# Storing the pairwise dot products with their wrapped columns: a wider SBUF staging tile and one store per partition group

A Trainium2 kernel in raw Bass, reviewed for correctness before it was run.

## The reference

~~~python
import numpy as np
import jax
import jax.numpy as jnp
def _softmax(x, axis=-1):
    return jax.nn.softmax(x, axis=axis)
def _gelu(x):
    return jax.nn.gelu(x, approximate=True)
def _silu(x):
    return jax.nn.silu(x)
def _sigmoid(x):
    return jax.nn.sigmoid(x)
def _layernorm(x, axis=-1, eps=1e-05):
    m = jnp.mean(x, axis=axis, keepdims=True)
    v = jnp.var(x, axis=axis, keepdims=True)
    return (x - m) / jnp.sqrt(v + eps)
def _scatter_add(tgt, idx, src, axis=0):
    return tgt.at[idx].add(src)
def _segment_sum(src, seg, n):
    return jax.ops.segment_sum(src, seg, n)
kernel_name = 'mk_dlrm_tower_d1_rec_r8_270b8a'
def setup_inputs(seed: int=0):
    np.random.seed(seed)
    _w = jnp.asarray
    def _rec_inputs():
        import jax
        import jax.numpy as jnp
        _tk = jax.random.key(seed)
        dense_ctx = jax.random.normal(jax.random.fold_in(_tk, 190), (2048, 16), jnp.float32)
        ids = jnp.stack([jax.random.randint(jax.random.fold_in(_tk, 200 + f), (2048,), 0, v, jnp.int32) for f, v in enumerate([12500, 1250, 1250, 125000, 1250, 1000, 12500, 1250, 1250, 12500, 1250, 1000, 12500, 12500, 1250, 1000, 12500, 1000, 1000, 12500, 1250, 12500, 1250, 1250, 1000, 1000, 1000])], axis=1)
        tbl_0 = 0.05 * jax.random.normal(jax.random.fold_in(_tk, 500 + 0), (12500, 128), jnp.float32)
        tbl_1 = 0.05 * jax.random.normal(jax.random.fold_in(_tk, 500 + 1), (1250, 128), jnp.float32)
        tbl_2 = 0.05 * jax.random.normal(jax.random.fold_in(_tk, 500 + 2), (1250, 128), jnp.float32)
        tbl_3 = 0.05 * jax.random.normal(jax.random.fold_in(_tk, 500 + 3), (125000, 128), jnp.float32)
        tbl_4 = 0.05 * jax.random.normal(jax.random.fold_in(_tk, 500 + 4), (1250, 128), jnp.float32)
        tbl_5 = 0.05 * jax.random.normal(jax.random.fold_in(_tk, 500 + 5), (1000, 128), jnp.float32)
        tbl_6 = 0.05 * jax.random.normal(jax.random.fold_in(_tk, 500 + 6), (12500, 128), jnp.float32)
        tbl_7 = 0.05 * jax.random.normal(jax.random.fold_in(_tk, 500 + 7), (1250, 128), jnp.float32)
        tbl_8 = 0.05 * jax.random.normal(jax.random.fold_in(_tk, 500 + 8), (1250, 128), jnp.float32)
        tbl_9 = 0.05 * jax.random.normal(jax.random.fold_in(_tk, 500 + 9), (12500, 128), jnp.float32)
        tbl_10 = 0.05 * jax.random.normal(jax.random.fold_in(_tk, 500 + 10), (1250, 128), jnp.float32)
        tbl_11 = 0.05 * jax.random.normal(jax.random.fold_in(_tk, 500 + 11), (1000, 128), jnp.float32)
        tbl_12 = 0.05 * jax.random.normal(jax.random.fold_in(_tk, 500 + 12), (12500, 128), jnp.float32)
        tbl_13 = 0.05 * jax.random.normal(jax.random.fold_in(_tk, 500 + 13), (12500, 128), jnp.float32)
        tbl_14 = 0.05 * jax.random.normal(jax.random.fold_in(_tk, 500 + 14), (1250, 128), jnp.float32)
        tbl_15 = 0.05 * jax.random.normal(jax.random.fold_in(_tk, 500 + 15), (1000, 128), jnp.float32)
        tbl_16 = 0.05 * jax.random.normal(jax.random.fold_in(_tk, 500 + 16), (12500, 128), jnp.float32)
        tbl_17 = 0.05 * jax.random.normal(jax.random.fold_in(_tk, 500 + 17), (1000, 128), jnp.float32)
        tbl_18 = 0.05 * jax.random.normal(jax.random.fold_in(_tk, 500 + 18), (1000, 128), jnp.float32)
        tbl_19 = 0.05 * jax.random.normal(jax.random.fold_in(_tk, 500 + 19), (12500, 128), jnp.float32)
        tbl_20 = 0.05 * jax.random.normal(jax.random.fold_in(_tk, 500 + 20), (1250, 128), jnp.float32)
        tbl_21 = 0.05 * jax.random.normal(jax.random.fold_in(_tk, 500 + 21), (12500, 128), jnp.float32)
        tbl_22 = 0.05 * jax.random.normal(jax.random.fold_in(_tk, 500 + 22), (1250, 128), jnp.float32)
        tbl_23 = 0.05 * jax.random.normal(jax.random.fold_in(_tk, 500 + 23), (1250, 128), jnp.float32)
        tbl_24 = 0.05 * jax.random.normal(jax.random.fold_in(_tk, 500 + 24), (1000, 128), jnp.float32)
        tbl_25 = 0.05 * jax.random.normal(jax.random.fold_in(_tk, 500 + 25), (1000, 128), jnp.float32)
        tbl_26 = 0.05 * jax.random.normal(jax.random.fold_in(_tk, 500 + 26), (1000, 128), jnp.float32)
        _rk = jax.random.fold_in(_tk, 7)
        W_top1 = 0.0521996 * jax.random.normal(jax.random.fold_in(_tk, 801), (367, 512), jnp.float32)
        W_top2 = 0.0441942 * jax.random.normal(jax.random.fold_in(_tk, 802), (512, 256), jnp.float32)
        W_top3 = 0.0625 * jax.random.normal(jax.random.fold_in(_tk, 803), (256, 1), jnp.float32)
        b_top1 = jnp.zeros((512,), jnp.float32)
        b_top2 = jnp.zeros((256,), jnp.float32)
        return (dense_ctx, ids, tbl_0, tbl_1, tbl_2, tbl_3, tbl_4, tbl_5, tbl_6, tbl_7, tbl_8, tbl_9, tbl_10, tbl_11, tbl_12, tbl_13, tbl_14, tbl_15, tbl_16, tbl_17, tbl_18, tbl_19, tbl_20, tbl_21, tbl_22, tbl_23, tbl_24, tbl_25, tbl_26, W_top1, b_top1, W_top2, b_top2, W_top3)
    dense_ctx, ids, tbl_0, tbl_1, tbl_2, tbl_3, tbl_4, tbl_5, tbl_6, tbl_7, tbl_8, tbl_9, tbl_10, tbl_11, tbl_12, tbl_13, tbl_14, tbl_15, tbl_16, tbl_17, tbl_18, tbl_19, tbl_20, tbl_21, tbl_22, tbl_23, tbl_24, tbl_25, tbl_26, W_top1, b_top1, W_top2, b_top2, W_top3 = _rec_inputs()
    def _L0_rec_setup():
        import jax, jax.numpy as jnp
        import numpy as np
        def _tri_indices(num_feas):
            return np.array([i * num_feas + j for j in range(1, num_feas) for i in range(j)], dtype=np.int32)
        key = jax.random.key(seed)
        batch, num_feas, embed_dim = (2048, 27, 128)
        inputs = jax.random.normal(key, (batch, num_feas, embed_dim), dtype=jnp.float32)
        return {'inputs': inputs, 'num_feas': num_feas}
    _L0_rec_all = _L0_rec_setup()
    _L0_rec_in = {k: v for k, v in _L0_rec_all.items() if k in ()}
    del _L0_rec_all
    return {'dense_ctx': dense_ctx, 'ids': ids, 'tbl_0': tbl_0, 'tbl_1': tbl_1, 'tbl_2': tbl_2, 'tbl_3': tbl_3, 'tbl_4': tbl_4, 'tbl_5': tbl_5, 'tbl_6': tbl_6, 'tbl_7': tbl_7, 'tbl_8': tbl_8, 'tbl_9': tbl_9, 'tbl_10': tbl_10, 'tbl_11': tbl_11, 'tbl_12': tbl_12, 'tbl_13': tbl_13, 'tbl_14': tbl_14, 'tbl_15': tbl_15, 'tbl_16': tbl_16, 'tbl_17': tbl_17, 'tbl_18': tbl_18, 'tbl_19': tbl_19, 'tbl_20': tbl_20, 'tbl_21': tbl_21, 'tbl_22': tbl_22, 'tbl_23': tbl_23, 'tbl_24': tbl_24, 'tbl_25': tbl_25, 'tbl_26': tbl_26, 'W_top1': W_top1, 'b_top1': b_top1, 'W_top2': W_top2, 'b_top2': b_top2, 'W_top3': W_top3}
def reference(dense_ctx, ids, tbl_0, tbl_1, tbl_2, tbl_3, tbl_4, tbl_5, tbl_6, tbl_7, tbl_8, tbl_9, tbl_10, tbl_11, tbl_12, tbl_13, tbl_14, tbl_15, tbl_16, tbl_17, tbl_18, tbl_19, tbl_20, tbl_21, tbl_22, tbl_23, tbl_24, tbl_25, tbl_26, W_top1, b_top1, W_top2, b_top2, W_top3):
    import jax
    import jax.numpy as jnp
    def _L0_rec_ref(inputs, num_feas):
        import jax, jax.numpy as jnp
        import numpy as np
        def _tri_indices(num_feas):
            return np.array([i * num_feas + j for j in range(1, num_feas) for i in range(j)], dtype=np.int32)
        dot = jnp.einsum('bnd,bmd->bnm', inputs, inputs)
        idx = jnp.asarray(_tri_indices(num_feas))
        flat = dot.reshape(inputs.shape[0], num_feas * num_feas)
        return flat[:, idx]
    e = jnp.stack([tbl_0[ids[:, 0]], tbl_1[ids[:, 1]], tbl_2[ids[:, 2]], tbl_3[ids[:, 3]], tbl_4[ids[:, 4]], tbl_5[ids[:, 5]], tbl_6[ids[:, 6]], tbl_7[ids[:, 7]], tbl_8[ids[:, 8]], tbl_9[ids[:, 9]], tbl_10[ids[:, 10]], tbl_11[ids[:, 11]], tbl_12[ids[:, 12]], tbl_13[ids[:, 13]], tbl_14[ids[:, 14]], tbl_15[ids[:, 15]], tbl_16[ids[:, 16]], tbl_17[ids[:, 17]], tbl_18[ids[:, 18]], tbl_19[ids[:, 19]], tbl_20[ids[:, 20]], tbl_21[ids[:, 21]], tbl_22[ids[:, 22]], tbl_23[ids[:, 23]], tbl_24[ids[:, 24]], tbl_25[ids[:, 25]], tbl_26[ids[:, 26]]], axis=1)
    z = _L0_rec_ref(e, 27)
    z = z.reshape(z.shape[0], -1)
    h = jnp.concatenate([z, dense_ctx], axis=1)
    h = jnp.maximum(h @ W_top1 + b_top1, 0.0)
    h = jnp.maximum(h @ W_top2 + b_top2, 0.0)
    y = h @ W_top3
    return y
_drawn_inputs = setup_inputs
def setup_inputs(seed=0):
    import zlib
    import numpy as np
    out = dict(_drawn_inputs(seed))
    spreads = {'b_top1': (0.0, 0.1), 'b_top2': (0.0, 0.1)}
    factors = {}
    for name, (base, spread) in spreads.items():
        noise = np.random.default_rng([zlib.crc32(name.encode()), seed]).standard_normal(out[name].shape)
        drawn = base * np.exp(spread * noise) if base else spread * noise
        out[name] = jnp.asarray(drawn.astype(out[name].dtype))
    for name, factor in factors.items():
        out[name] = (out[name] * factor).astype(out[name].dtype)
    return out
~~~

## The kernel before

This version passed the check below.

~~~python
import numpy as np
SAMPLES, DIM, FEATURES, DENSE = 2048, 128, 27, 16
TILE, TILES_PER_SLAB = 128, 4
SLAB = TILE * TILES_PER_SLAB
SLABS = SAMPLES // SLAB
GROUPS, GROUP = 4, 32
HALF = GROUP // 2
PICKED_ROWS = {5: 1000, 11: 1000, 15: 1000, 17: 1000, 18: 1000, 24: 1000, 25: 1000, 26: 1000}
PICKED = list(PICKED_ROWS)
GATHERED = [f for f in range(FEATURES) if f not in PICKED]
NP, NG = len(PICKED), len(GATHERED)
ORDER = GATHERED + PICKED
CHUNK = 125
CHUNKS = [PICKED_ROWS[f] // CHUNK for f in PICKED]
FIRST = [sum(CHUNKS[:k]) for k in range(NP)]
ALL = sum(CHUNKS)
SHIFTS = (FEATURES - 1) // 2
WRAPPED = FEATURES + SHIFTS
PARTS = 3
ANCHORS = FEATURES // PARTS
PAIRS = ANCHORS * SHIFTS
DENSE_IN = [8, 8, 0]
PART_ROWS = [PAIRS + d for d in DENSE_IN]
H1, H2 = 512, 256
H1C, H2C = H1 // 128, H2 // 128
PER_BANK = 4
BANKFULS = [GATHERED[a:a + PER_BANK] for a in range(0, NG, PER_BANK)]
NB = len(BANKFULS)
RING = 7
RAW = 2
RAW_SIZE = max(CHUNKS) * DIM
LAST_PIECES = [(0, 2), (2, 3), (3, 4)]
MLP = H1C + H2C + 1
TRIPS = [(s, 0, TILES_PER_SLAB) for s in range(SLABS - 1)] + [(SLABS - 1, a, b) for a, b in LAST_PIECES]
WHOLE = SLABS - 1
TURN, PICK, DOTS, LAYER = range(4)
def turn(tile, *banks):
    return [(TURN, tile, j) for j in banks]
def pick_of(*features):
    return [(PICK, 0, k) for k in features]
def dots_of(tile, *halves):
    return [(DOTS, tile, h) for h in halves]
def layer_of(*results, piece=None):
    return [(LAYER, piece, m) for m in results]
BANKS = range(NB)
BEFORE = -1
FIRST_STEPS = (turn(1, 0, 1) + dots_of(0, 0, 1) + turn(1, 2, 3, 4) + pick_of(0) + dots_of(1, 0, 1) + pick_of(1)
               + turn(2, *BANKS) + pick_of(2) + dots_of(2, 0) + pick_of(3) + dots_of(2, 1) + pick_of(4)
               + turn(3, *BANKS) + pick_of(5, 6) + dots_of(3, 0) + pick_of(7) + dots_of(3, 1))
STEPS = (turn(0, 0, 1) + pick_of(0) + turn(0, 2, 3, 4) + pick_of(1) + dots_of(0, 0, 1) + layer_of(0)
         + turn(1, 0, 1) + layer_of(1) + turn(1, 2, 3, 4) + pick_of(2) + dots_of(1, 0) + pick_of(3) + dots_of(1, 1)
         + turn(2, 0, 1) + layer_of(2) + turn(2, 2, 3, 4) + pick_of(4) + dots_of(2, 0) + layer_of(3) + pick_of(5)
         + dots_of(2, 1)
         + turn(3, 0, 1) + layer_of(4) + turn(3, 2, 3, 4) + pick_of(6) + dots_of(3, 0) + pick_of(7) + dots_of(3, 1)
         + layer_of(5, 6))
LAST_STEPS = (turn(0, *BANKS) + dots_of(0, 0, 1) + layer_of(0, 1)
              + turn(1, 0, 1) + layer_of(2) + turn(1, 2, 3, 4) + layer_of(3) + dots_of(1, 0) + layer_of(4)
              + dots_of(1, 1) + layer_of(5, 6)
              + turn(2, *BANKS) + dots_of(2, 0, 1) + layer_of(0, 1, 2, 3, 4, 5, piece=0)
              + turn(3, *BANKS) + layer_of(6, piece=0) + dots_of(3, 0, 1) + layer_of(*range(MLP), piece=1)
              + layer_of(*range(MLP), piece=2))
EARLY = 2
def first_layer_rows():
    rows = []
    dense = FEATURES * (FEATURES - 1) // 2
    for part in range(PARTS):
        for i in range(part * ANCHORS, (part + 1) * ANCHORS):
            for k in range(1, SHIFTS + 1):
                a, b = sorted((ORDER[i], ORDER[(i + k) % FEATURES]))
                rows.append(b * (b - 1) // 2 + a)
        rows += range(dense, dense + DENSE_IN[part])
        dense += DENSE_IN[part]
    return rows
def dense_by_trip(dense):
    tiles = dense.reshape(SLABS, TILES_PER_SLAB, GROUPS, GROUP, DENSE)
    return np.concatenate([tiles[s, a:b].transpose(3, 1, 0, 2).reshape(DENSE, -1) for s, a, b in TRIPS], axis=1)
def constants():
    ident = np.eye(128, dtype=np.float32)
    row_of = np.concatenate([n * np.arange(CHUNK)[:, None] + np.arange(n)[None, :] for n in CHUNKS], axis=1)
    spread = np.repeat(np.eye(NP, dtype=np.float32)[:, :, None], CHUNK, axis=2).reshape(NP, NP * CHUNK)
    return ident, row_of.astype(np.float32), np.ascontiguousarray(spread)
def build(nc, ids, picked_ids, tables, denseT, w1, b1, w2, b2, w3, ident_in, row_of_in, spread_in, out):
    from contextlib import ExitStack
    import concourse.bass as bass
    from concourse import mybir
    from concourse.alu_op_type import AluOpType as ALU
    F32, F16, F32R, I32, U32 = mybir.dt.float32, mybir.dt.float16, mybir.dt.float32r, mybir.dt.int32, mybir.dt.uint32
    ACT = mybir.ActivationFunctionType
    grams = nc.dram_tensor("grams", [FEATURES, WRAPPED, SLAB], F32, kind="Internal").ap()
    last_grams = [nc.dram_tensor(f"last_grams{i}", [FEATURES, WRAPPED, (b - a) * TILE], F32, kind="Internal").ap()
                  for i, (a, b) in enumerate(LAST_PIECES)]
    Q = SLAB // GROUPS
    ctx = ExitStack()
    with ctx:
        def sb(name, shape, dt=F32):
            return ctx.enter_context(nc.sbuf_tensor(name, shape, dt))
        def pb(name):
            return ctx.enter_context(nc.psum_tensor(name, [128, 512], F32))
        def sem(name):
            return ctx.enter_context(nc.semaphore(name))
        ident = sb("ident", [128, 128])
        row_of = sb("row_of", [CHUNK, ALL])
        spread = sb("spread", [NP, NP * CHUNK], F16)
        pids = sb("pids", [NP, SAMPLES], F16)
        index = sb("index", [128, TILES_PER_SLAB, FEATURES], I32)
        rows = sb("rows", [128, 2, NG, DIM])
        hi = sb("hi", [CHUNK, ALL * DIM], F32R)
        lo = sb("lo", [CHUNK, ALL * DIM], F32R)
        onehot = sb("onehot", [CHUNK, RING, SLAB], F32R)
        pickedT = sb("pickedT", [128, 2, NP, SLAB])
        eT = sb("eT", [128, TILE, FEATURES])
        z = sb("z", [128, FEATURES, Q])
        raw = z[:, :, :].rearrange("p j q -> p (j q)")
        zT = sb("zT", [max(PART_ROWS), PARTS, SLAB])
        w1s = sb("w1s", [max(PART_ROWS), PARTS, H1])
        w2s = sb("w2s", [128, H1C, H2])
        w3s = sb("w3s", [128, H2C])
        b1s = sb("b1s", [128, H1C])
        b2s = sb("b2s", [128, H2C])
        h1 = sb("h1", [128, H1C, SLAB])
        h2 = sb("h2", [128, H2C, SLAB])
        ys = sb("ys", [1, SLAB])
        spread_raw = zT[0:NP, :, :].rearrange("p a b -> p (a b)")[:, 0:NP * CHUNK]
        near = h2[0:CHUNK, :, :]
        pids_raw = h1[0:NP, :, :].rearrange("p a b -> p (a b)").bitcast(I32)
        turned = [pb(f"turned{k}") for k in range(2)]
        idb = [pb(f"idb{k}") for k in range(2)]
        pick = pb("pick")
        dots = [pb(f"dots{k}") for k in range(2)]
        layer = pb("layer")
        first_banks = [pick, layer]
        index_loaded = [sem(f"index_loaded{t}") for t in range(TILES_PER_SLAB)]
        gathered = [sem(f"gathered{k}") for k in range(2)]
        ident_loaded = sem("ident_loaded")
        small_loaded = sem("small_loaded")
        weights_loaded = sem("weights_loaded")
        raw_loaded = [sem(f"raw_loaded{k}") for k in range(RAW)]
        hi_split, lo_split = sem("hi_split"), sem("lo_split")
        ids_ready, ids_near, dots_cleared = sem("ids_ready"), sem("ids_near"), sem("dots_cleared")
        turned_filled, turned_copied = sem("turned_filled"), sem("turned_copied")
        vector_turned_copied = sem("vector_turned_copied")
        idb_filled = sem("idb_filled")
        onehot_ready, onehot_used = sem("onehot_ready"), sem("onehot_used")
        pick_copied, picked_placed = sem("pick_copied"), sem("picked_placed")
        dots_filled, dots_copied = sem("dots_filled"), sem("dots_copied")
        grams_stored, zT_loaded = sem("grams_stored"), sem("zT_loaded")
        layer_filled, layer_copied = sem("layer_filled"), sem("layer_copied")
        y_stored, table_in = sem("y_stored"), sem("table_in")
        waited = sem("waited")
        def raw_of(k):
            return raw[0:CHUNK, (k % RAW) * RAW_SIZE:(k % RAW) * RAW_SIZE + CHUNKS[k] * DIM]
        def table_of(k):
            return slice(FIRST[k] * DIM, (FIRST[k] + CHUNKS[k]) * DIM)
        def layer_place(trip, m):
            if not isinstance(trip, int) or trip < WHOLE:
                return layer, slice(0, SLAB)
            _, t0, t1 = TRIPS[trip]
            return [layer, pick, idb[0], idb[1]][(MLP * (trip - WHOLE) + m) % 4], slice(t0 * TILE, t1 * TILE)
        def shared(t, j):
            m = NB * t + j + 1
            return NB * TILES_PER_SLAB * WHOLE + (m + 1) // 2, m // 2
        def used_before(i):
            return i - RING if i >= RING else max(j for j in range(ALL) if j % RING == i) - ALL
        GRAM_STORES, ZT_LOADS = 2 * GROUPS, PARTS + 2
        block = ctx.enter_context(nc.Block())
        @block.gpsimd
        def _(pool):
            def slab(s, first):
                for t in range(TILES_PER_SLAB):
                    n = s * TILES_PER_SLAB + t
                    pool.wait_ge(index_loaded[t], 16 * (s + 1))
                    if not (first and t < 2):
                        pool.wait_ge(turned_filled, NB * (n - 1))
                    pool.sem_inc(waited, 1)
                    for a, f in enumerate(GATHERED):
                        pool.indirect_dma_start(
                            rows[:, t % 2, a, :], None, tables[f],
                            bass.IndirectOffsetOnAxis(ap=index[:, t, f:f + 1].bitcast(U32), axis=0),
                        ).then_inc(gathered[t % 2], 16)
            slab(0, True)
            with pool.Fori(1, SLABS) as s:
                slab(s, False)
        @block.sync
        def _(sp):
            by_tile = ids.rearrange("(n p) f -> p n f", p=TILE)
            tables_by_row = [tables[f].rearrange("(p c) d -> p (c d)", c=c) for f, c in zip(PICKED, CHUNKS)]
            for t in range(TILES_PER_SLAB):
                sp.dma_start(index[:, t, :], by_tile[:, t, :]).then_inc(index_loaded[t], 16)
                if t < RAW:
                    sp.dma_start(raw_of(t), tables_by_row[t]).then_inc(raw_loaded[t], 16)
            for k in range(RAW, NP):
                sp.wait_ge(hi_split, k - RAW + 1)
                sp.wait_ge(lo_split, k - RAW + 1)
                sp.dma_start(raw_of(k), tables_by_row[k]).then_inc(raw_loaded[k % RAW], 16)
            at = 0
            for part, r in enumerate(PART_ROWS):
                sp.dma_start(w1s[0:r, part, :], w1[at:at + r, :]).then_inc(weights_loaded, 16)
                at += r
            sp.dma_start(w2s[:, :, :], w2.rearrange("(c p) n -> p c n", p=128)).then_inc(weights_loaded, 16)
            sp.dma_start(w3s[:, :], w3).then_inc(weights_loaded, 16)
            sp.dma_start(b1s[:, :], b1).then_inc(weights_loaded, 16)
            sp.dma_start(b2s[:, :], b2).then_inc(weights_loaded, 16)
            def next_indices(s):
                for t in range(TILES_PER_SLAB):
                    sp.wait_ge(gathered[t % 2], 16 * NG * (2 * s + t // 2 + 1))
                    sp.sem_inc(waited, 1)
                    sp.dma_start(index[:, t, :], by_tile[:, bass.ds((s + 1) * TILES_PER_SLAB + t, 1), :]
                                 .rearrange("p n f -> p (n f)")).then_inc(index_loaded[t], 16)
            def pairs_to_partitions(trip, first):
                whole = not isinstance(trip, int) or trip < WHOLE
                s, t0, t1 = (trip, 0, TILES_PER_SLAB) if whole else TRIPS[trip]
                sp.wait_ge(dots_copied, 2 * (TILES_PER_SLAB * s + t1))
                sp.sem_inc(waited, 1)
                if not first:
                    sp.wait_ge(zT_loaded, 16 * ZT_LOADS * trip)
                to = grams if whole else last_grams[trip - WHOLE]
                n = (t1 - t0) * TILE
                each = n // GROUPS
                for g in range(GROUPS):
                    for at, width in ((0, FEATURES), (FEATURES, SHIFTS)):
                        sp.dma_start(to[:, at:at + width, g * each:(g + 1) * each],
                                     z[g * 32:g * 32 + FEATURES, 0:width, t0 * GROUP:t1 * GROUP])\
                          .then_inc(grams_stored, 16)
                if not first:
                    sp.wait_ge(layer_filled, MLP * ((trip if whole else WHOLE) - 1) + H1C)
                    sp.sem_inc(waited, 1)
                at = 0
                cols = slice(t0 * TILE, t1 * TILE)
                for part, d in enumerate(DENSE_IN):
                    if d:
                        sp.dma_start(zT[PAIRS:PAIRS + d, part, cols], denseT[at:at + d, bass.ds(s * SLAB + t0 * TILE, n)])\
                          .then_inc(zT_loaded, 16)
                        at += d
                sp.wait_ge(grams_stored, 16 * GRAM_STORES * (trip + 1))
                for part in range(PARTS):
                    i = part * ANCHORS
                    src = bass.AP(to.tensor, (i * WRAPPED + i + 1) * n, [[(WRAPPED + 1) * n, ANCHORS], [n, SHIFTS], [1, n]])
                    sp.dma_start(zT[0:PAIRS, part, cols], src).then_inc(zT_loaded, 16)
            def store_y(trip):
                whole = not isinstance(trip, int) or trip < WHOLE
                s, t0, t1 = (trip, 0, TILES_PER_SLAB) if whole else TRIPS[trip]
                sp.wait_ge(layer_copied, MLP * (trip + 1))
                sp.sem_inc(waited, 1)
                dst = out[bass.ds(s * SLAB + t0 * TILE, (t1 - t0) * TILE), :]
                sp.dma_start(dst.rearrange("(t g q) o -> o g t q", g=GROUPS, q=GROUP),
                             ys[:, t0 * TILE:t1 * TILE].rearrange("o (g t q) -> o g t q", g=GROUPS, q=GROUP))\
                  .then_inc(y_stored, 16)
            next_indices(0)
            pairs_to_partitions(0, True)
            with sp.Fori(1, SLABS - 1) as s:
                next_indices(s)
                pairs_to_partitions(s, False)
                store_y(s - 1)
            pairs_to_partitions(WHOLE, False)
            store_y(WHOLE - 1)
            for trip in range(WHOLE + 1, len(TRIPS)):
                pairs_to_partitions(trip, False)
                store_y(trip - 1)
            store_y(len(TRIPS) - 1)
            sp.wait_ge(y_stored, 16 * len(TRIPS))
        @block.scalar
        def _(act):
            for dst, src in ((row_of[:, :], row_of_in), (spread_raw, spread_in), (pids_raw, picked_ids)):
                act.dma_start(dst, src).then_inc(small_loaded, 16)
            act.dma_start(ident[:, :], ident_in).then_inc(ident_loaded, 16)
            act.wait_ge(dots_cleared, 1)
            nc.scalar.copy(ys[:, 0:1], dots[0][0:1, 0:1]).then_inc(table_in, 1)
            def copy_turned(s, t, j, first):
                n = s * TILES_PER_SLAB + t
                if j < 2 and not (first and t == 0):
                    act.wait_ge(dots_filled, 2 * n)
                act.wait_ge(turned_filled, NB * n + j + 1)
                a, fs = j * PER_BANK, len(BANKFULS[j])
                nc.scalar.copy(eT[:, :, a:a + fs].rearrange("p b f -> p f b"),
                               turned[(NB * t + j) % 2][:, 0:fs * TILE].rearrange("p (f b) -> p f b", f=fs))\
                  .then_inc(turned_copied, 1)
            def place_picked(s, t):
                act.wait_ge(pick_copied, NP * (s + 1))
                nc.scalar.copy(eT[:, :, NG:FEATURES].rearrange("p b f -> p f b"),
                               pickedT[:, bass.ds(s % 2, 1), :, t * TILE:(t + 1) * TILE]
                               .rearrange("p o f b -> p (o f) b")).then_inc(picked_placed, 1)
            def copy_pick(s, k, bank):
                act.wait_ge(onehot_used, ALL * s + FIRST[k] + CHUNKS[k])
                nc.scalar.copy(pickedT[:, bass.ds(s % 2, 1), k, :].rearrange("p o b -> p (o b)"), bank[:, :])\
                  .then_inc(pick_copied, 1)
            def copy_layer(trip, m):
                act.wait_ge(layer_filled, MLP * trip + m + 1)
                bank, cols = layer_place(trip, m)
                src = bank[:, 0:cols.stop - cols.start]
                if m < H1C:
                    op = nc.scalar.activation(h1[:, m, cols], src, ACT.Relu, bias=b1s[:, m:m + 1])
                elif m < H1C + H2C:
                    op = nc.scalar.activation(h2[:, m - H1C, cols], src, ACT.Relu, bias=b2s[:, m - H1C:m - H1C + 1])
                else:
                    if not isinstance(trip, int) or trip > 0:
                        act.wait_ge(y_stored, 16 * (trip if not isinstance(trip, int) or trip < WHOLE else WHOLE))
                    op = nc.scalar.copy(ys[:, cols], src[0:1, :])
                op.then_inc(layer_copied, 1)
            def copy_dots(s, t, h, first):
                if t == 0 and h == 0 and not first:
                    act.wait_ge(grams_stored, 16 * GRAM_STORES * s)
                act.wait_ge(dots_filled, 2 * (s * TILES_PER_SLAB + t) + h + 1)
                q = t % TILES_PER_SLAB * GROUP + h * HALF
                nc.scalar.copy(z[:, :, q:q + HALF].rearrange("p j q -> p q j"),
                               dots[h][:, 0:HALF * FEATURES].rearrange("p (q j) -> p q j", q=HALF))\
                  .then_inc(dots_copied, 1)
            def slab(s, steps, first, last=False):
                for kind, at, x in steps:
                    if kind == TURN and last:
                        if (NB * at + x) % 2 == 0:
                            copy_turned(s, at, x, first)
                    elif kind == TURN:
                        copy_turned(s, at, x, first)
                        if x == 0:
                            place_picked(s, at)
                    elif kind == PICK:
                        copy_pick(s + 1, x, pick)
                    elif kind == DOTS:
                        copy_dots(s, at, x, first)
                    elif at is None:
                        copy_layer(s - 1, x)
                    else:
                        copy_layer(WHOLE + at, x)
            def copy_ids(k):
                act.wait_ge(idb_filled, k + 1)
                if k >= 2:
                    act.wait_ge(onehot_ready, FIRST[k - 1])
                nc.scalar.copy(near[:, k % 2, :], idb[k % 2][0:CHUNK, :]).then_inc(ids_near, 1)
            def split_high(k):
                act.wait_ge(raw_loaded[k % RAW], 16 * (k // RAW + 1))
                nc.scalar.copy(hi[:, table_of(k)], raw_of(k)).then_inc(hi_split, 1)
            split_high(0)
            copy_ids(0)
            split_high(1)
            copy_ids(1)
            for k in range(NP):
                copy_pick(0, k, first_banks[k % 2])
                if k == EARLY:
                    for j in BANKS:
                        copy_turned(0, 0, j, True)
                if k + 2 < NP:
                    copy_ids(k + 2)
                    split_high(k + 2)
            place_picked(0, 0)
            act.wait_ge(weights_loaded, 16 * (PARTS + 4))
            slab(0, FIRST_STEPS, True)
            with act.Fori(1, SLABS - 1) as s:
                slab(s, STEPS, False)
            slab(SLABS - 1, LAST_STEPS, False, last=True)
        @block.vector
        def _(dve):
            for d in dots:
                nc.vector.memset(d[:, :], 0.0).then_inc(dots_cleared, 1)
            dve.wait_ge(small_loaded, 48)
            nc.vector.tensor_copy(spread[:, :], spread_raw).then_inc(ids_ready, 1)
            nc.vector.tensor_copy(pids[:, :], pids_raw).then_inc(ids_ready, 1)
            def one_hots(s, k, first):
                if first:
                    dve.wait_ge(ids_near, k + 1)
                    spread_out = near[:, k % 2, :]
                else:
                    dve.wait_ge(idb_filled, NP * s + k + 1)
                    spread_out = idb[k % 2][0:CHUNK, :]
                for i in range(FIRST[k], FIRST[k] + CHUNKS[k]):
                    if not (first and i < RING):
                        dve.wait_ge(onehot_used, ALL * s + used_before(i) + 1)
                    nc.vector.tensor_scalar(onehot[:, i % RING, :], spread_out, row_of[:, i:i + 1], None,
                                            ALU.is_equal).then_inc(onehot_ready, 1)
            for k in range(NP):
                dve.wait_ge(hi_split, k + 1)
                nc.vector.tensor_tensor(lo[:, table_of(k)], raw_of(k), hi[:, table_of(k)].bitcast(F32),
                                        ALU.subtract).then_inc(lo_split, 1)
                one_hots(0, k, True)
            with dve.Fori(1, SLABS) as s:
                for k in range(NP):
                    one_hots(s, k, False)
            for t in range(TILES_PER_SLAB):
                dve.wait_ge(dots_filled, 2 * (TILES_PER_SLAB * WHOLE + t))
                if t == 0:
                    dve.wait_ge(pick_copied, NP * SLABS)
                nc.vector.tensor_copy(eT[:, :, NG:FEATURES].rearrange("p b f -> p f b"),
                                      pickedT[:, WHOLE % 2, :, t * TILE:(t + 1) * TILE]).then_inc(picked_placed, 1)
                for j in BANKS:
                    if (NB * t + j) % 2 == 1:
                        dve.wait_ge(turned_filled, NB * (TILES_PER_SLAB * WHOLE + t) + j + 1)
                        a, fs = j * PER_BANK, len(BANKFULS[j])
                        nc.vector.tensor_copy(eT[:, :, a:a + fs].rearrange("p b f -> p f b"),
                                              turned[1][:, 0:fs * TILE].rearrange("p (f b) -> p f b", f=fs))\
                          .then_inc(vector_turned_copied, 1)
        @block.tensor
        def _(pe):
            def turn_rows(s, t, j, first, last=False):
                n = s * TILES_PER_SLAB + t
                if j == 0:
                    pe.wait_ge(gathered[t % 2], 16 * NG * (2 * s + t // 2 + 1))
                if last and NB * t + j >= 2:
                    by_scalar, by_vector = shared(t, j - 2)
                    if (NB * t + j) % 2 == 0:
                        pe.wait_ge(turned_copied, by_scalar)
                    else:
                        pe.wait_ge(vector_turned_copied, by_vector)
                elif not (first and t == 0 and j < 2):
                    pe.wait_ge(turned_copied, NB * n + j - 1)
                for c in range(len(BANKFULS[j])):
                    op = nc.tensor.transpose(turned[(NB * t + j) % 2][:, c * TILE:(c + 1) * TILE],
                                             rows[:, t % 2, j * PER_BANK + c, :], ident[:, :])
                op.then_inc(turned_filled, 1)
            def spread_ids(s, k, first):
                if not (first and k < 2):
                    pe.wait_ge(onehot_ready, ALL * s + (FIRST[k - 1] if k >= 2 else 0))
                    pe.sem_inc(waited, 1)
                nc.tensor.matmul(idb[k % 2][0:CHUNK, :], spread[:, k * CHUNK:(k + 1) * CHUNK],
                                 pids[:, bass.ds(s * SLAB, SLAB)], start=True, stop=True).then_inc(idb_filled, 1)
            def pick_feature(s, k, bank, first):
                if k + 1 < NP:
                    spread_ids(s, k + 1, first)
                if not first or k >= 2:
                    pe.wait_ge(pick_copied, k - 1 if first else NP * s + k)
                if first:
                    pe.wait_ge(lo_split, k + 1)
                for c in range(CHUNKS[k]):
                    i = FIRST[k] + c
                    pe.wait_ge(onehot_ready, ALL * s + i + 1)
                    part = slice(i * DIM, (i + 1) * DIM)
                    nc.tensor.matmul(bank[:, :], hi[:, part], onehot[:, i % RING, :], start=c == 0, stop=False)
                    nc.tensor.matmul(bank[:, :], lo[:, part], onehot[:, i % RING, :], start=False,
                                     stop=c == CHUNKS[k] - 1).then_inc(onehot_used, 1)
            def dot_products(s, t, h, first, last=False):
                n = s * TILES_PER_SLAB + t
                if h == 0:
                    if last:
                        by_scalar, by_vector = shared(t, NB - 1)
                        pe.wait_ge(turned_copied, by_scalar)
                        pe.wait_ge(vector_turned_copied, by_vector)
                    else:
                        pe.wait_ge(turned_copied, NB * (n + 1))
                    pe.wait_ge(picked_placed, n + 1)
                if first and t == 0:
                    pe.wait_ge(dots_cleared, h + 1)
                else:
                    pe.wait_ge(dots_copied, 2 * n + h - 1)
                for q in range(HALF):
                    for g in range(GROUPS):
                        b = g * GROUP + h * HALF + q
                        op = nc.tensor.matmul(dots[h][g * 32:g * 32 + FEATURES, q * FEATURES:(q + 1) * FEATURES],
                                              eT[:, b, :], eT[:, b, :], start=True, stop=True, tile_position=(0, 32 * g))
                op.then_inc(dots_filled, 1)
            def dense_layer(trip, m):
                if m == 0:
                    pe.wait_ge(zT_loaded, 16 * ZT_LOADS * (trip + 1))
                bank, cols = layer_place(trip, m)
                if not isinstance(trip, int) or trip < WHOLE:
                    if not (isinstance(trip, int) and trip == 0 and m == 0):
                        pe.wait_ge(layer_copied, MLP * trip + m)
                else:
                    bank_free = max(MLP * trip + m - 3, MLP * WHOLE)
                    layer_read = MLP * trip + (0 if m < H1C else H1C if m < H1C + H2C else H1C + H2C)
                    pe.wait_ge(layer_copied, max(bank_free, layer_read))
                if m < H1C:
                    terms = [(w1s[0:r, p, m * 128:(m + 1) * 128], zT[0:r, p, cols]) for p, r in enumerate(PART_ROWS)]
                elif m < H1C + H2C:
                    a = (m - H1C) * 128
                    terms = [(w2s[:, c, a:a + 128], h1[:, c, cols]) for c in range(H1C)]
                else:
                    terms = [(w3s[:, c:c + 1], h2[:, c, cols]) for c in range(H2C)]
                to = bank[0:128 if m < MLP - 1 else 1, 0:cols.stop - cols.start]
                for i, (w, x) in enumerate(terms):
                    op = nc.tensor.matmul(to, w, x, start=i == 0, stop=i == len(terms) - 1)
                op.then_inc(layer_filled, 1)
            def slab(s, steps, first, last=False):
                if any(kind == PICK for kind, _, _ in steps):
                    spread_ids(s + 1, 0, False)
                for kind, at, x in steps:
                    if kind == TURN:
                        turn_rows(s, at, x, first, last)
                    elif kind == PICK:
                        pick_feature(s + 1, x, pick, False)
                    elif kind == DOTS:
                        dot_products(s, at, x, first, last)
                    elif at is None:
                        dense_layer(s - 1, x)
                    else:
                        dense_layer(WHOLE + at, x)
            pe.wait_ge(ids_ready, 2)
            spread_ids(0, 0, True)
            for k in range(NP):
                pick_feature(0, k, first_banks[k % 2], True)
                if k == EARLY:
                    pe.wait_ge(ident_loaded, 16)
                    for j in BANKS:
                        turn_rows(0, 0, j, True)
            pe.wait_ge(weights_loaded, 16 * (PARTS + 4))
            slab(0, FIRST_STEPS, True)
            with pe.Fori(1, SLABS - 1) as s:
                slab(s, STEPS, False)
            pe.wait_ge(pick_copied, NP * SLABS)
            slab(SLABS - 1, LAST_STEPS, False, last=True)
def kernel(**inputs):
    import concourse.bacc as bacc
    from concourse import mybir
    from concourse.bass_utils import run_bass_kernel_spmd
    nc = bacc.Bacc("TRN2", target_bir_lowering=False, num_devices=1)
    ids = np.ascontiguousarray(inputs["ids"])
    w1 = np.asarray(inputs["W_top1"])
    ident, row_of, spread = constants()
    arrays = {
        "ids": ids,
        "picked_ids": np.ascontiguousarray(ids.T[PICKED]),
        "denseT": dense_by_trip(np.asarray(inputs["dense_ctx"])),
        "w1": np.ascontiguousarray(w1[first_layer_rows()]),
        "b1": np.ascontiguousarray(np.asarray(inputs["b_top1"]).reshape(H1C, 128).T),
        "w2": np.ascontiguousarray(inputs["W_top2"]),
        "b2": np.ascontiguousarray(np.asarray(inputs["b_top2"]).reshape(H2C, 128).T),
        "w3": np.ascontiguousarray(np.asarray(inputs["W_top3"]).reshape(H2C, 128).T),
        "ident_in": ident, "row_of_in": row_of, "spread_in": spread,
    }
    arrays |= {f"tbl_{f}": np.ascontiguousarray(inputs[f"tbl_{f}"]) for f in range(FEATURES)}
    aps = {n: nc.dram_tensor(f"in_{n}", a.shape, mybir.dt.from_np(a.dtype), kind="ExternalInput").ap()
           for n, a in arrays.items()}
    tables = [aps.pop(f"tbl_{f}") for f in range(FEATURES)]
    out = nc.dram_tensor("out_y", [SAMPLES, 1], mybir.dt.float32, kind="ExternalOutput").ap()
    build(nc, tables=tables, out=out, **aps)
    result = run_bass_kernel_spmd(nc, [{f"in_{n}": a for n, a in arrays.items()}], core_ids=[0])
    return result.results[0]["out_y"]
~~~

## The change

The Gram rows in DRAM hold 27 columns plus 13 repeated ones, so that a single diagonal access pattern can pick the pairs. Previously each partition group was stored with two DMAs, the second re-sending columns 0..12. Now `z` is widened to `WRAPPED` columns and the repeat is made on chip, by ScalarE in the first three slabs and by VectorE in the last one, where ScalarE is busier. Each group then needs one store, which halves `GRAM_STORES`, and a new semaphore `dots_wrapped` tells the store queue when the repeated columns are ready.

~~~diff
--- before.py
+++ after.py
@@ -108,9 +108,9 @@
         lo = sb("lo", [CHUNK, ALL * DIM], F32R)
         onehot = sb("onehot", [CHUNK, RING, SLAB], F32R)
         pickedT = sb("pickedT", [128, 2, NP, SLAB])
         eT = sb("eT", [128, TILE, FEATURES])
-        z = sb("z", [128, FEATURES, Q])
+        z = sb("z", [128, WRAPPED, Q])
         raw = z[:, :, :].rearrange("p j q -> p (j q)")
         zT = sb("zT", [max(PART_ROWS), PARTS, SLAB])
         w1s = sb("w1s", [max(PART_ROWS), PARTS, H1])
         w2s = sb("w2s", [128, H1C, H2])
@@ -141,9 +141,9 @@
         vector_turned_copied = sem("vector_turned_copied")
         idb_filled = sem("idb_filled")
         onehot_ready, onehot_used = sem("onehot_ready"), sem("onehot_used")
         pick_copied, picked_placed = sem("pick_copied"), sem("picked_placed")
-        dots_filled, dots_copied = sem("dots_filled"), sem("dots_copied")
+        dots_filled, dots_copied, dots_wrapped = sem("dots_filled"), sem("dots_copied"), sem("dots_wrapped")
         grams_stored, zT_loaded = sem("grams_stored"), sem("zT_loaded")
         layer_filled, layer_copied = sem("layer_filled"), sem("layer_copied")
         y_stored, table_in = sem("y_stored"), sem("table_in")
         waited = sem("waited")
@@ -155,14 +155,17 @@
             if not isinstance(trip, int) or trip < WHOLE:
                 return layer, slice(0, SLAB)
             _, t0, t1 = TRIPS[trip]
             return [layer, pick, idb[0], idb[1]][(MLP * (trip - WHOLE) + m) % 4], slice(t0 * TILE, t1 * TILE)
+        def repeated(t, h):
+            q = t * GROUP + h * HALF
+            return z[:, FEATURES:WRAPPED, q:q + HALF], z[:, 0:SHIFTS, q:q + HALF]
         def shared(t, j):
             m = NB * t + j + 1
             return NB * TILES_PER_SLAB * WHOLE + (m + 1) // 2, m // 2
         def used_before(i):
             return i - RING if i >= RING else max(j for j in range(ALL) if j % RING == i) - ALL
-        GRAM_STORES, ZT_LOADS = 2 * GROUPS, PARTS + 2
+        GRAM_STORES, ZT_LOADS = GROUPS, PARTS + 2
         block = ctx.enter_context(nc.Block())
         @block.gpsimd
         def _(pool):
             def slab(s, first):
@@ -209,19 +212,18 @@
             def pairs_to_partitions(trip, first):
                 whole = not isinstance(trip, int) or trip < WHOLE
                 s, t0, t1 = (trip, 0, TILES_PER_SLAB) if whole else TRIPS[trip]
                 sp.wait_ge(dots_copied, 2 * (TILES_PER_SLAB * s + t1))
+                sp.wait_ge(dots_wrapped, 2 * (TILES_PER_SLAB * s + t1))
                 sp.sem_inc(waited, 1)
                 if not first:
                     sp.wait_ge(zT_loaded, 16 * ZT_LOADS * trip)
                 to = grams if whole else last_grams[trip - WHOLE]
                 n = (t1 - t0) * TILE
                 each = n // GROUPS
                 for g in range(GROUPS):
-                    for at, width in ((0, FEATURES), (FEATURES, SHIFTS)):
-                        sp.dma_start(to[:, at:at + width, g * each:(g + 1) * each],
-                                     z[g * 32:g * 32 + FEATURES, 0:width, t0 * GROUP:t1 * GROUP])\
-                          .then_inc(grams_stored, 16)
+                    sp.dma_start(to[:, :, g * each:(g + 1) * each], z[g * 32:g * 32 + FEATURES, :, t0 * GROUP:t1 * GROUP])\
+                      .then_inc(grams_stored, 16)
                 if not first:
                     sp.wait_ge(layer_filled, MLP * ((trip if whole else WHOLE) - 1) + H1C)
                     sp.sem_inc(waited, 1)
                 at = 0
@@ -295,16 +297,18 @@
                     if not isinstance(trip, int) or trip > 0:
                         act.wait_ge(y_stored, 16 * (trip if not isinstance(trip, int) or trip < WHOLE else WHOLE))
                     op = nc.scalar.copy(ys[:, cols], src[0:1, :])
                 op.then_inc(layer_copied, 1)
-            def copy_dots(s, t, h, first):
+            def copy_dots(s, t, h, first, last):
                 if t == 0 and h == 0 and not first:
                     act.wait_ge(grams_stored, 16 * GRAM_STORES * s)
                 act.wait_ge(dots_filled, 2 * (s * TILES_PER_SLAB + t) + h + 1)
                 q = t % TILES_PER_SLAB * GROUP + h * HALF
-                nc.scalar.copy(z[:, :, q:q + HALF].rearrange("p j q -> p q j"),
+                nc.scalar.copy(z[:, 0:FEATURES, q:q + HALF].rearrange("p j q -> p q j"),
                                dots[h][:, 0:HALF * FEATURES].rearrange("p (q j) -> p q j", q=HALF))\
                   .then_inc(dots_copied, 1)
+                if not last:
+                    nc.scalar.copy(*repeated(t, h)).then_inc(dots_wrapped, 1)
             def slab(s, steps, first, last=False):
                 for kind, at, x in steps:
                     if kind == TURN and last:
                         if (NB * at + x) % 2 == 0:
@@ -315,9 +319,9 @@
                             place_picked(s, at)
                     elif kind == PICK:
                         copy_pick(s + 1, x, pick)
                     elif kind == DOTS:
-                        copy_dots(s, at, x, first)
+                        copy_dots(s, at, x, first, last)
                     elif at is None:
                         copy_layer(s - 1, x)
                     else:
                         copy_layer(WHOLE + at, x)
@@ -386,8 +390,11 @@
                         a, fs = j * PER_BANK, len(BANKFULS[j])
                         nc.vector.tensor_copy(eT[:, :, a:a + fs].rearrange("p b f -> p f b"),
                                               turned[1][:, 0:fs * TILE].rearrange("p (f b) -> p f b", f=fs))\
                           .then_inc(vector_turned_copied, 1)
+                for h in range(2):
+                    dve.wait_ge(dots_copied, 2 * (TILES_PER_SLAB * WHOLE + t) + h + 1)
+                    nc.vector.tensor_copy(*repeated(t, h)).then_inc(dots_wrapped, 1)
         @block.tensor
         def _(pe):
             def turn_rows(s, t, j, first, last=False):
                 n = s * TILES_PER_SLAB + t
~~~

## The check

The check is the build for the chip, then a run in the instruction-level simulator with its race detector on. The run must end, and the outputs must be finite and agree with the reference within bounds. The ways it can end:

A. it passes
B. a data race: two accesses to the same memory (SBUF, PSUM or DRAM) that nothing orders, a PSUM bank conflict among them
C. a semaphore race: a wait that different increments can meet, or an increment or clear that is not ordered with a wait and can change what the wait sees
D. deadlock or hang: instructions wait on each other for ever, whether the build finds the cycle, the simulator stops, or the run times out
E. NaN or inf turns up in an output or on the way
F. wrong values: finite, but they differ from the reference by more than the check allows
G. a read of memory that was never written or still holds another tile's data, or an access out of bounds
H. the build refuses the kernel: no space, an operand or instruction that the hardware rules do not allow, or a check of the builder such as low-precision accumulation
I. the chip stops the program with an error

## The review, before the run

**Wrap copy on ScalarE (highest risk).** In slabs 0 to 2, `copy_dots` issues two ScalarE instructions back to back:
- `nc.scalar.copy(z[:, 0:FEATURES, q:q + HALF]...)...then_inc(dots_copied, 1)`
- `nc.scalar.copy(*repeated(t, h)).then_inc(dots_wrapped, 1)`

The second reads `z[:, 0:13, q:q+16]`, which the first has just written. No wait stands between them.

Issue order on one engine does not guarantee that the write has landed. The Trainium skill (VectorE: DVE Perf Modes) reports stale same-engine reads after writes without a semaphore, including a ScalarE accumulator output used as the next op's scale.

The orders of traversal make the overlap tight. The first copy writes 432 elements per partition with q outer and j inner, so column q=15 lands last. The second reads j outer and q inner, so its 16th element already wants `z[:, 0, 15]`, written at position 405.

The existing code guards this kind of dependency. `pickedT` is written by ScalarE in `copy_pick` and read by ScalarE in `place_picked`, which first does `act.wait_ge(pick_copied, NP * (s + 1))`, a wait on ScalarE's own semaphore. No unguarded ScalarE or VectorE read of its own output was found in the earlier version, so its pass does not excuse this one.

The VectorE path of the last slab does wait: `dve.wait_ge(dots_copied, 2 * (TILES_PER_SLAB * WHOLE + t) + h + 1)`. The first exposed pair is slab 0, tile 0, half 0.

**`dots_wrapped` counts: safe.** ScalarE gives 8 per slab, 24 after slab 2. VectorE gives 8 more. SP waits for 8, 16, 24, then 28, 30, 32. VectorE cannot increment early: it needs `dots_copied` at 25, and that copy sits behind `act.wait_ge(grams_stored, 16 * GRAM_STORES * s)` = 192. SP reaches 192 only after its own wait for 24.

**`grams_stored`: safe.** There are four stores of 16 per trip, so 64, and both waits use `GRAM_STORES`.

**Reuse of `z`: safe.** ScalarE rewrites slab s only after all stores of slab s-1. VectorE's writes to columns 27..39 inherit that order through `dots_copied`. In the last slab, pieces use disjoint q ranges (0:64, 64:96, 96:128).

**`raw` alias: safe.** It covers the first 2048 elements of each row, and the wrapped area begins at 27*128 = 3456. Table reads finish before slab 0's dots through the `lo_split` and pick chain.

**Deadlock: none found.** VectorE now waits for tile t's dot copies before tile t+1's odd banks. `LAST_STEPS` places both dots halves of tile t before the turns of tile t+1 on PE and ScalarE, and those copies need nothing from VectorE's next tile.

**Space: safe.** `z` grows from 13,824 to 20,480 bytes per partition. Summing all the tensors gives about 204,450 bytes, under the roughly 208 KiB usable.

**Shapes and layout: safe.** Source and destination of each store are both [27, 40, each]. Column 27+k equals column k, as the two old stores had it. The diagonal access pattern is unchanged.

**Unwritten reads: safe.** The wrap copies take all 128 partitions. `dots` is cleared with memset, and `copy_dots` copies every partition, so rows 27..31 of each group hold zeros.

**PSUM and numerics: unchanged.** The wrap is an fp32 SBUF-to-SBUF copy, with source and destination in disjoint columns.

The place that deserves the least trust is the pair of consecutive ScalarE copies in `copy_dots`. It lacks `act.wait_ge(dots_copied, 2 * (s * TILES_PER_SLAB + t) + h + 1)` before the second. The race detector should report an unordered write and read of `z`.

Chances: A 0.15, B 0.78, C 0.02, D 0.01, E 0.005, F 0.015, G 0.005, H 0.01, I 0.005.

Forecast: B.

## The result

The version failed with a data race.

~~~text
RaceCondition: Single-core race (core 0)
READ(z) without proper synchronization with prior op WRITE(z) which is Activation instruction #39, but this READ is only synchronized with Activation instructions through #35.
Prior Instruction I-864 : ACT TensorCopy wait:S[dots_filled]>=1 out=[dt.float32@z_set:[[5120, 128], [1, 16], [128, 27]]] in=[dt.float32@dots0_set:[[512, 128], [1, 432]]]  update:S[dots_copied]++1
Current Instruction I-865 : ACT TensorCopy out=[dt.float32@z_set+3456:[[5120, 128], [128, 13], [1, 16]]] in=[dt.float32@z_set:[[5120, 128], [128, 13], [1, 16]]]  update:S[dots_wrapped]++1
  Fi
~~~

## The repair

A later version passed the same check. Against the failing version:

~~~diff
--- before.py
+++ after.py
@@ -307,6 +307,7 @@
                                dots[h][:, 0:HALF * FEATURES].rearrange("p (q j) -> p q j", q=HALF))\
                   .then_inc(dots_copied, 1)
                 if not last:
+                    act.wait_ge(dots_copied, 2 * (s * TILES_PER_SLAB + t) + h + 1)
                     nc.scalar.copy(*repeated(t, h)).then_inc(dots_wrapped, 1)
             def slab(s, steps, first, last=False):
                 for kind, at, x in steps:
~~~

## Why

**The fault.** In slabs 0 to 2, `copy_dots` issues two ScalarE instructions with nothing between them but `if not last:`. The first writes `z[:, 0:FEATURES, q:q + HALF]` and increments `dots_copied`. The second, `nc.scalar.copy(*repeated(t, h)).then_inc(dots_wrapped, 1)`, reads `z[:, 0:SHIFTS, q:q + HALF]`, columns 0 to 12 of that same area. Program order on ScalarE was the only thing relating them, and the race detector does not accept that as an order between these two copies.

**Reading the message.** The row step 5120 is 40*128, the widened `z`. The offset 3456 is 27*128, the first wrapped column. The prior write waits for `dots_filled` at 1, which is 2*(0*4+0)+0+1, so this is slab 0, tile 0, half 0. The current instruction is printed with no wait at all.

**Why #35 and #39.** Before `slab(0, FIRST_STEPS, True)`, ScalarE issues:
- 4 DMA starts
- 1 copy into `ys`
- 8 `split_high` and 8 `copy_ids`
- 8 `copy_pick`
- 5 `copy_turned` for tile 0
- 1 `place_picked(0, 0)`

That makes 35, if the detector numbers from 1 and counts DMA starts but not waits. `FIRST_STEPS` opens with `turn(1, 0, 1)`, which gives `copy_turned`, `place_picked(0, 1)` and `copy_turned`, #36 to #38. The first dot copy is then #39.

The newest ScalarE work that comes back to ScalarE through PE is `place_picked(0, 0)`. The dot products waited for `turned_copied` at 5 and `picked_placed` at 1, and ScalarE then waited for `dots_filled`. So ScalarE knew its own work as finished only through #35. The numbering convention is not printed, but the count fits exactly.

**The repair.** One line is added before the second copy: `act.wait_ge(dots_copied, 2 * (s * TILES_PER_SLAB + t) + h + 1)`. Only `copy_dots` increments `dots_copied`, once per half. The threshold is therefore reached by exactly the copy just issued, and by no other instruction. The increment is attached to that copy; the Trainium skill (PSUM — Partial Sum Buffer) says that engine-attached updates fire on completion.

This is a cure and not a way of silencing the check: the read now starts after the write has finished. The line sits inside the function, so it covers all 24 pairs, 3 slabs of 8 halves. It adds no deadlock of its own, since the increment it needs comes from the instruction in front of it. It repeats the pattern of `place_picked`, which waits for ScalarE's own `pick_copied`.

**What was not at fault.** The repair touches nothing else, and the repaired version passed. So the wider `z`, the halved `GRAM_STORES`, the single store per group, the `dots_wrapped` counts and the VectorE branch of the last slab all stand. The VectorE branch already had its wait on `dots_copied`.

**Not settled.** The report names one pair and its text is cut off, so no run shows the same report for later halves or slabs; the code there is the same. No run shows what values the unguarded read would have returned, nor what the added wait costs in time.

## On a chip

It may well do harm: the wrapped columns could take stale bytes of `z` (table data left through `raw` in slab 0, an older slab's dot products later) and give wrong pair products without an error. The Trainium skill (VectorE: DVE Perf Modes) reports a consecutive VectorE copy seeing the writer's last columns stale, and for ScalarE a stale accumulator output used as the next op's scale. A plain ScalarE copy after a ScalarE copy is not among the cases measured there, and no chip run is shown.

## The review in hindsight

The review was right in letter, place and first exposed pair. The deciding step was to treat the new wrap copy as a read of data that the same engine had just written and to look for the wait between the two: "No wait stands between them."

Two comparisons in the code made this firm. `place_picked` waits for ScalarE's own `pick_copied`, so the kernel already guards such dependencies. The VectorE path of the same change waits for `dots_copied`, while the ScalarE path does not. The check that the earlier version held no unguarded self-read also closed off the argument that its pass excuses this one.

The wait named as missing is, term for term, the line that the repair adds. No real flaw shows: the counts, space, layout and deadlock points called safe are borne out by the repaired version's pass.

## What to carry to other kernels

When a change adds an instruction that reads what the same engine has just written, look for a semaphore wait between the two; under explicit semaphores, issue order is not completion. Compare how the kernel handles its other same-engine dependencies and how the twin path on another engine handles this one, since a wait present in one and absent in the other can mark a gap. The cure can be a wait on the producer's own completion semaphore at the exact count that the producer reaches.
